# A change to a kernel

A Trainium2 kernel in raw Bass. Each change is traced through the code before it is run; then its result is given, and at the end why.

## The inputs

From the reference program:

~~~python
kernel_name = 'mk_flamingo_gated_d1_seqx_r4_667d55'
~~~

The reference program's inputs, by name, type and shape:

~~~text
x: float32 [8, 112, 256]
ctx_1024: float32 [8, 375, 256]
g_xattn: float32 [1]
g_ffn: float32 [1]
L0_xattn_Wq: float32 [256, 256]
L0_xattn_bq: float32 [256]
L0_xattn_Wk: float32 [256, 256]
L0_xattn_bk: float32 [256]
L0_xattn_Wv: float32 [256, 256]
L0_xattn_bv: float32 [256]
L0_xattn_Wo: float32 [256, 256]
L0_xattn_bo: float32 [256]
L0_ffn_gate_w: float32 [256, 8]
L0_ffn_gate_b: float32 [8]
L0_ffn_sw1: float32 [1, 256, 512]
L0_ffn_sb1: float32 [1, 512]
L0_ffn_sw2: float32 [1, 256, 256]
L0_ffn_sb2: float32 [1, 256]
L0_ffn_rw1: float32 [8, 256, 512]
L0_ffn_rb1: float32 [8, 512]
L0_ffn_rw2: float32 [8, 256, 256]
L0_ffn_rb2: float32 [8, 256]
~~~

## The kernel

This version passes the check below. Parts that the changes do not touch are left out, as marked.

~~~python
from contextlib import ExitStack
import concourse.bass as bass
from concourse import mybir
BF16 = mybir.dt.bfloat16
I32 = mybir.dt.int32
U32 = mybir.dt.uint32
F32 = mybir.dt.float32
F32R = mybir.dt.float32r
ALU = mybir.AluOpType
ACT = mybir.ActivationFunctionType
AX = mybir.AxisListType
B, S, D = 8, 112, 256
HEADS, HD = 16, 16
KC = D // 128
TOK = B * S
HALF = TOK // 2
G = 4
NG = HEADS // G
E = 9
ER = 8
F = 256
PIECES = 3
PW = 512
EPS = 1e-5
NEG = -1e30
LEAST = -3e38
PART = 128
TOP = 2
NT = TOP * TOK // PART + ER - 1
POOL_SUMS = (0, 3, 6)
XG = 4
NV = 4
def block_kernel(nc, x, ctxT, wqT, wkT, wvT, woT, bqk, bvo, gates, gate_w, gate_b, w_all, b_routed,
                 b1_shared, b2_shared, out):
    with ExitStack() as ctx:
        def sb(name, shape, dt=F32, scope=ctx):
            return scope.enter_context(nc.sbuf_tensor(name, shape, dt))
        def sem(name):
            return ctx.enter_context(nc.semaphore(name))
# ... lines 40 to 49 left out
        att = ctx.enter_context(ExitStack())
        qT = sb("qT", [128, KC, TOK], scope=att)
        kT = sb("kT", [128, KC, TOK], scope=att)
        wv_sb = sb("wv_sb", [128, KC, D], scope=att)
        wo_sb = sb("wo_sb", [128, KC, D], scope=att)
# ... lines 55 to 70 left out
        wk_sb = sb("wk_sb", [128, KC, D], scope=early)
        ctxT_sb = sb("ctxT_sb", [128, KC, TOK], scope=early)
        xhatT = sb("xhatT", [128, KC, HALF], scope=early)
        early.close()
        pT_sb = sb("pT_sb", [S, 2, G, S], scope=att)
# ... lines 76 to 95 left out
        both = sb("both", [S, 2 * B, ER], BF16)
        rank = sb("rank", [S, B, ER])
        before = sb("before", [S, S], BF16)
# ... lines 99 to 146 left out
        route = ctx.enter_context(ExitStack())
        x2T_hi = sb("x2T_hi", [128, KC, TOK], F32R, scope=route)
        x2T = sb("x2T", [128, KC, TOK], scope=route)
        x2T_lo = sb("x2T_lo", [128, KC, TOK], F32R, scope=route)
        g_sh = x2T
        gs_hi = sb("gs_hi", [128, KC, TOK], F32R, scope=route)
        gs_lo = sb("gs_lo", [128, KC, TOK], F32R, scope=route)
        abu = sb("abu", [128, 3 * HALF], scope=route)
        a_sh = [abu[:, 0:HALF], x2n_all[:, 0:HALF]]
        b_sh = [abu[:, HALF:2 * HALF], x2n_all[:, HALF:2 * HALF]]
        u_sh = [abu[:, 2 * HALF:3 * HALF], x2n_all[:, 2 * HALF:3 * HALF]]
        slot_hot = sb("slot_hot", [S, TOP * B, PART], F32R, scope=route)
        tile_val = sb("tile_val", [S, TOP * B, NV, NT], F32R, scope=route)
# ... lines 160 to 162 left out
        x_rows = nc.dram_tensor("x_rows", [TOK, D], F32, kind="Internal").ap()
        y_rows = nc.dram_tensor("y_rows", [TOP * TOK + NT * PART, D], F32, kind="Internal").ap()
        bank = [ctx.enter_context(nc.psum_tensor(f"bank{n}", [128, 512], F32)) for n in range(8)]
        def grid(t, p, n, w):
            return t[0:p, 0:n * w].rearrange("p (n w) -> p n w", n=n)
# ... lines 168 to 206 left out
        s_fc = sem("expert_consts_ready")
        s_x2hi, s_x2t32 = sem("x2T_hi_ready"), sem("x2T_ready")
        s_xr, s_hot, s_pos, s_cnt = sem("x_rows_stored"), sem("hot_ready"), sem("pos_ready"), sem("counts_ready")
        s_te, s_eh = sem("tile_experts_ready"), sem("e_hot_ready")
# ... lines 211 to 223 left out
        s_chain = sem("router_step")
        s_x2t, s_x2lo = sem("x2n_transposed"), sem("x2T_lo_ready")
        s_lg = sem("logits_ready")
        s_gexp = sem("gate_exp_ready")
# ... lines 228 to 233 left out
        def head_rows(h):
            return slice(HD * (h % 8), HD * (h % 8) + HD)
        @block.sync
        def _(sp):
            def load_x(n):
                half = slice(n * B // 2, (n + 1) * B // 2)
                sp.dma_start(x_sb[:, half, :], x[:, half, :]).then_inc(s_x[n], 16)
            def load_ctx(n):
                half = slice(n * HALF, (n + 1) * HALF)
                sp.dma_start(ctxT_sb[:, :, half], ctxT[:, :, half]).then_inc(s_ctx[n], 16)
            load_ctx(0)
# ... lines 245 to 254 left out
            def load_keys(p, h):
                g = h // G
                sp.dma_start(k_diag[head_rows(h), g::2, h % G, bass.ds(p % 2 * 2, 2), :],
                             kT[head_rows(h), :, bass.ds(p * (2 * S), 2 * S)]).then_inc(s_kd[g], 16)
            def load_weights(e, j):
                sp.wait_ge(s_wlo, PIECES * (e - 1) + j + 1)
                sp.dma_start(raw[:, j, :], w_all[bass.ds(PIECES * e + j, 1)].rearrange("a p n -> (a p) n"))\
                    .then_inc(s_raw[j], 16)
            def load_ahead(p, first=False, more=True):
                for b in range(2):
                    for g in range(NG):
                        if g:
                            load_weights(2 * p + 1 + b, g - 1)
                        if more and b == 0:
                            for h in (2 * g, 2 * g + 1):
                                if h % G == 0:
                                    if not first:
                                        sp.wait_ge(s_sc, NG * (2 * p - 1) + h // G + 3)
                                    sp.wait_ge(s_kd[h // G], 16 * G * (p + 1))
                                load_keys(p + 1, h)
# ... lines 275 to 294 left out
                sp.dma_start(x_rows.rearrange("(b s) d -> s b d", s=S)[:, half, :], x2n[:, half, :])\
                    .then_inc(s_xr, 16)
            sp.wait_ge(s_brow, 2)
            sp.wait_ge(s_fc, 1)
            sp.dma_start(bias[0:ER, :].bitcast(F32), b_hi[:, :].bitcast(F32)).then_inc(s_bias, 16)
            sp.dma_start(bias[ER:2 * ER, :].bitcast(F32), b_lo[:, :].bitcast(F32)).then_inc(s_bias, 16)
            for n in range(2):
                sp.wait_ge(s_yw[n], 16 * ((NT + 1 - n) // 2))
            for b in range(B):
                sp.dma_start(y_back[:, :, b, :],
                             y_rows[0:TOP * TOK, :].rearrange("(k b s) d -> s k b d", k=TOP, s=S)[:, :, b, :])\
                    .then_inc(s_yback[b], 16)
            for b in range(B):
                sp.wait_ge(s_fin[b], 1)
                sp.dma_start(out[b], acc[:, b, :]).then_inc(s_out, 16)
            sp.wait_ge(s_out, 16 * B)
        @block.gpsimd
        def _(pool):
            nc.gpsimd.memset(ident[:, :], 0.0).then_inc(s_const, 1)
            nc.gpsimd.memset(mask[:, :], 0.0).then_inc(s_const, 1)
            pool.wait_ge(s_const, 2)
            nc.gpsimd.affine_select(out=ident[:, :], in_=ident[:, :], compare_op=ALU.not_equal, fill=1.0,
                                    base=0, pattern=[[-1, 128]], channel_multiplier=1).then_inc(s_const, 1)
            nc.gpsimd.affine_select(out=mask[:, :], in_=mask[:, :], compare_op=ALU.is_ge, fill=NEG,
                                    base=0, pattern=[[-1, S]], channel_multiplier=1).then_inc(s_const, 1)
            nc.gpsimd.memset(k_diag[:, :, :, :, :], 0.0).then_inc(s_zero, 1)
            nc.gpsimd.memset(v_pad[:, :, :, :, :], 0.0).then_inc(s_const, 1)
            def split(e, j):
                    at = bass.ds(PW * (PIECES * e + j), PW)
                    pool.wait_ge(s_whi, PIECES * e + j + 1)
                    nc.gpsimd.tensor_tensor(w_lo[:, at], raw[:, j, :], w_hi[:, at], ALU.subtract)\
                        .then_inc(s_wlo, 1)
            def shift(b, g):
                pool.wait_ge(s_mk, NG * b + g + 1)
                nc.gpsimd.tensor_tensor(sc_sb[:, g % 2, :, :], sc_sb[:, g % 2, :, :],
                                        rowmax[:, g % 2, :].unsqueeze(2).to_broadcast([S, G, S]), ALU.subtract)\
                    .then_inc(s_sh, 1)
            with pool.Fori(0, B, 2) as b:
                for n in range(2):
                    for g in range(NG):
                        shift(b + n, g)
                        if g:
                            split(b + n, g - 1)
            for j in range(PIECES):
                split(E - 1, j)
            pool.wait_ge(s_wlo, PIECES * E)
            pool.wait_ge(s_x2, B)
            nc.gpsimd.memset(bias[:, :].bitcast(F32), 0.0).then_inc(s_fc, 1)
            small = dict(allow_small_or_imprecise_dtypes=True)
            nc.gpsimd.iota(rank[:, :, :], pattern=[[0, B], [1, ER]], base=-ER, channel_multiplier=0, **small)
            nc.gpsimd.iota(iota_j[:, :, :], pattern=[[0, ER], [PART, 7]], base=0, channel_multiplier=0, **small)
            nc.gpsimd.iota(iota_t[:, :, :], pattern=[[1, NT], [0, ER]], base=0, channel_multiplier=0, **small)
            nc.gpsimd.iota(iota_tok[:, :], pattern=[[1, NT]], base=0, channel_multiplier=0, **small)
            nc.gpsimd.iota(iota_p[:, :], pattern=[[1, PART]], base=0, channel_multiplier=0, **small)
            nc.gpsimd.iota(row8[:, :], pattern=[[0, 1]], base=0, channel_multiplier=1, **small).then_inc(s_fc, 1)
            nc.gpsimd.iota(dump[:, :], pattern=[[-PART, NT]], base=-TOP * TOK, channel_multiplier=-1, **small)
            nc.gpsimd.iota(vals[:, :, 1], pattern=[[S, TOP * B]], base=0, channel_multiplier=1, **small)
            nc.gpsimd.memset(vals[:, :, 0], 1.0)
            nc.gpsimd.memset(ones_b[:, :], 1.0)
            nc.gpsimd.memset(both[:, 0:B, :], 0.0)
            nc.gpsimd.memset(before[:, :], 1.0)
            nc.gpsimd.memset(less[:, :, :], 1.0).then_inc(s_fc, 1)
            pool.wait_ge(s_fc, 3)
            nc.gpsimd.affine_select(out=before[:, :], in_=before[:, :], compare_op=ALU.is_gt, fill=0.0,
                                    base=0, pattern=[[1, S]], channel_multiplier=-1)
            nc.gpsimd.affine_select(out=less[:, :, :], in_=less[:, :, :], compare_op=ALU.is_gt, fill=0.0,
                                    base=0, pattern=[[1, ER], [-1, ER]], channel_multiplier=0).then_inc(s_fc, 1)
            for n in range(2):
                for k in range(KC):
                    at = slice(n * HALF, (n + 1) * HALF)
                    pool.wait_ge(s_x2t32, 2 * n + k + 1)
                    pool.wait_ge(s_x2hi, 2 * n + k + 1)
                    nc.gpsimd.tensor_tensor(x2T_lo[:, k, at], x2T[:, k, at], x2T_hi[:, k, at], ALU.subtract)\
                        .then_inc(s_x2lo, 1)
            for n in range(2):
                for m in range(KC):
                    t = 2 * n + m
                    a, b, u, at = a_sh[t % 2], b_sh[t % 2], u_sh[t % 2], slice(n * HALF, (n + 1) * HALF)
                    pool.wait_ge(s_aa, t + 1)
                    nc.gpsimd.tensor_tensor(u, u, a, ALU.mult).then_inc(s_pu, 1)
                    pool.wait_ge(s_bb, t + 1)
                    pool.wait_ge(s_pu, t + 1)
                    nc.gpsimd.tensor_tensor(g_sh[:, m, at], u, b, ALU.mult).then_inc(s_gs, 1)
            def gather(t):
                if t >= XG:
                    pool.wait_ge(s_xtp, t - XG + 1)
                nc.gpsimd.indirect_dma_start(
                    xg[:, t % XG, :], None, x_rows, bass.IndirectOffsetOnAxis(ap=tok_i[:, t:t + 1], axis=0),
                    bounds_check=TOK - 1).then_inc(s_xg[t % XG], 16)
            def scatter(t):
                pool.wait_ge(s_yo, t + 1)
                nc.gpsimd.indirect_dma_start(
                    y_rows, bass.IndirectOffsetOnAxis(ap=row_i[:, t:t + 1], axis=0), ye[:, t % 2, :], None,
                    bounds_check=TOP * TOK + NT * PART - 1).then_inc(s_yw[t % 2], 16)
            pool.wait_ge(s_idx, 1)
            pool.wait_ge(s_xr, 32)
            pool.wait_ge(s_us, 8)
            for t in range(NT + XG + 1):
                if t < NT:
                    gather(t)
                if t > XG:
                    scatter(t - XG - 1)
            pool.wait_ge(s_xs, B)
            for n, b in enumerate(POOL_SUMS):
                pool.wait_ge(s_yback[b], 16)
                nc.gpsimd.tensor_tensor(acc[:, b, :], y_back[:, 0, b, :], y_back[:, 1, b, :], ALU.add)\
                    .then_inc(s_psum, 1)
                pool.wait_ge(s_psum, n + 1)
                nc.gpsimd.tensor_tensor(acc[:, b, :], acc[:, b, :], x_sb[:, b, :], ALU.add).then_inc(s_fin[b], 1)
        @block.tensor
        def _(pe):
            def keep_clock(n, ps=bank[7]):
                for _ in range(n):
                    nc.tensor.matmul(ps[:, 0:256], ident[:, :], ident[:, :].unsqueeze(1).to_broadcast([128, 2, 128]),
                                     start=True, stop=True)
            def project(ps, w, rhs, m, n):
                for k in range(KC):
                    last = nc.tensor.matmul(ps[:, 0:HALF], w[:, k, m * 128:(m + 1) * 128],
                                            rhs[:, k, n * HALF:(n + 1) * HALF], start=(k == 0), stop=(k == KC - 1))
                return last
            def keys(n):
                pe.wait_ge(s_ctx[n], 16)
                if n:
                    pe.wait_ge(s_xts, KC)
                for m in range(KC):
                    project(bank[2 * n + m], wk_sb, ctxT_sb, m, n).then_inc(s_k, 1)
            def turn_xhat(n):
                for b in range(4 * n, 4 * n + 4):
                    pe.wait_ge(s_xh, b + 1)
                    for k in range(KC):
                        mm = nc.tensor.transpose(bank[2 * n + 2 + k][:, (b % 4) * S:(b % 4 + 1) * S],
                                                 xhat[:, b, k * 128:(k + 1) * 128], ident[0:S, 0:S])
                mm.then_inc(s_xt, 1)
            def queries(n):
                pe.wait_ge(s_xts, KC * (n + 1))
                for m in range(KC):
                    if n:
                        pe.wait_ge(s_kt, KC + m + 1)
                    project(bank[4 - 2 * n + m], wq_sb, xhatT, m, 0).then_inc(s_q, 1)
            def values(p):
                if p >= 2:
                    pe.wait_ge(s_vs, p - 1)
                for b in (2 * p, 2 * p + 1):
                    for k in range(KC):
                        mm = nc.tensor.matmul(bank[6 + p % 2][0:S, (b % 2) * D:(b % 2 + 1) * D],
                                              ctxT_sb[:, k, b * S:(b + 1) * S], wv_sb[:, k, :],
                                              start=(k == 0), stop=(k == KC - 1))
                mm.then_inc(s_v, 1)
            pe.wait_ge(s_const, 3)
            keep_clock(4)
            pe.wait_ge(s_wk, 16)
            keys(0)
# ... lines 447 to 452 left out
            def scores(b, g, first):
                if g % 2 == 0:
                    pe.wait_ge(s_qn[g // 2], b + 1)
                pe.wait_ge(s_kd[g % 2], 16 * G * (b // 2 + 1))
                if not (first and g < 2):
                    pe.wait_ge(s_mk, NG * b + g - 1)
                nc.tensor.matmul(sc_ps[g % 2], q_now[:, g // 2, :],
                                 k_diag[:, g, :, bass.ds(b % 4, 1), :].rearrange("p h o s -> p h (o s)"),
                                 start=True, stop=True).then_inc(s_sc, 1)
            def turn(b, g, first):
                pe.wait_ge(s_ex, NG * b + g + 1)
                if not (first and g < 2):
                    pe.wait_ge(s_pts, NG * b + g - 1)
                for h in range(G):
                    mm = nc.tensor.transpose(pT_ps[g % 2][:, h, :], probs[:, g, h, :], ident[0:S, 0:S])
                mm.then_inc(s_pt, 1)
# ... lines 469 to 481 left out
            def turn_rsum(b, first):
                pe.wait_ge(s_re, b + 1)
                if not first:
                    pe.wait_ge(s_rts, b)
                for k in range(KC):
                    mm = nc.tensor.transpose(rT_ps[:, k, :],
                                             rexp[:, 8 * k:8 * k + 8, :].rearrange("p a d -> p (a d)"),
                                             ident[0:S, 0:S])
                mm.then_inc(s_rt, 1)
            def out_proj(b, first):
                pe.wait_ge(s_on, b + 1)
                if first:
                    pe.wait_ge(s_wo, 16)
                    pe.wait_ge(s_vs, B // 2)
                else:
                    pe.wait_ge(s_yb, b)
                for k in range(KC):
                    mm = nc.tensor.matmul(y_ps, oT_sb[:, k, :], wo_sb[:, k, :], start=(k == 0), stop=(k == KC - 1))
                mm.then_inc(s_y, 1)
            def attend(i, now=True, more=True, last=True, second=False, third=False):
                for g in range(NG):
                    if now and g:
                        scores(i, g, False)
                    if not now and g == 1:
                        keep_clock(4)
                    if last and g == 1:
                        out_proj(i - 2, third)
                    turn(i - 1, g, second)
                    if g:
                        pv(i - 1, g - 1, second)
                turn_rsum(i - 1, second)
                if more:
                    scores(i + 1, 0, False)
                pv(i - 1, NG - 1, second)
            pe.wait_ge(s_kt, KC)
            scores(0, 0, True)
            keys(1)
            pe.wait_ge(s_qt, KC)
            turn_xhat(1)
            scores(0, 1, True)
            scores(0, 2, True)
            queries(1)
            scores(0, 3, True)
            values(2)
            values(3)
            pe.wait_ge(s_qt, 2 * KC)
            scores(1, 0, False)
            attend(1, last=False, second=True)
            attend(2, third=True)
            with pe.Fori(3, B - 1) as i:
                attend(i)
            attend(B - 1, more=False)
            attend(B, now=False, more=False)
            keep_clock(2)
            out_proj(B - 1, False)
            pe.wait_ge(s_pts, NG * B)
            def turn_x2(b):
                pe.wait_ge(s_xh, B + b + 1)
                for k in range(KC):
                    mm = nc.tensor.transpose(bank[2 * (b // 4) + k][:, (b % 4) * S:(b % 4 + 1) * S],
                                             x2n[:, b, k * 128:(k + 1) * 128], ident[0:S, 0:S])
                return mm
            def logits(b):
                pe.wait_ge(s_x2t32, KC * (b // 4 + 1))
                for k in range(KC):
                    mm = nc.tensor.matmul(lg_ps[:, b, :], x2T[:, k, b * S:(b + 1) * S], gw_sb[:, k, :],
                                          start=False, stop=(b == B - 1 and k == KC - 1))
                return mm
            for b in range(4):
                mm = turn_x2(b)
            mm.then_inc(s_x2t, 1)
            keep_clock(2)
            pe.wait_ge(s_gl, 32)
            pe.wait_ge(s_yb, B)
            nc.tensor.matmul(lg_ps, ident[0:1, 0:1].to_broadcast([1, S]),
                             gb_row[:, :].unsqueeze(1).to_broadcast([1, B, ER]), start=True, stop=False)
            for b in range(4):
                logits(b)
            for b in range(4, B):
                mm = turn_x2(b)
            mm.then_inc(s_x2t, 1)
            keep_clock(2)
            for b in range(4, B):
                mm = logits(b)
            mm.then_inc(s_lg, 1)
            SHARED = (E - 1) * PIECES * PW
            def shared_up(n, between=None):
                pe.wait_ge(s_x2lo, 2 * (n + 1))
                for m in range(KC):
                    for half in range(2):
                        if between and m and half:
                            between()
                        if n == 0:
                            pe.wait_ge(s_x2hi, 4)
                        else:
                            pe.wait_ge(s_bb if half else s_aa, m + 1)
                        for k in range(KC):
                            at = SHARED + k * PW + half * F + m * 128
                            terms = ((w_hi, x2T_hi), (w_hi, x2T_lo), (w_lo, x2T_hi))
                            for i, (w, xt) in enumerate(terms):
                                mm = nc.tensor.matmul(bank[2 * m + half][:, 0:HALF], w[:, at:at + 128],
                                                      xt[:, k, n * HALF:(n + 1) * HALF],
                                                      start=(k == 0 and i == 0), stop=(k == KC - 1 and i == 2))
                        mm.then_inc(s_us, 1)
            def count_pairs():
                pe.wait_ge(s_fc, 4)
                pe.wait_ge(s_hot, 1)
                for b in range(B):
                    mm = nc.tensor.matmul(cnt_ps, ones_b[:, :], both[:, B + b, :], start=(b == 0), stop=(b == B - 1))
                mm.then_inc(s_cnt, 1)
                nc.tensor.matmul(pos_ps, before[:, :], both[:, B:, :], start=True, stop=False)
                for back in range(1, B):
                    mm = nc.tensor.matmul(pos_ps, ones_b[:, 0:S], both[:, B - back:2 * B - back, :],
                                          start=False, stop=(back == B - 1))
                mm.then_inc(s_pos, 1)
            pe.wait_ge(s_wlo, PIECES * E)
            shared_up(0, between=count_pairs)
            shared_up(1)
            def shared_down(n):
                pe.wait_ge(s_gsl, 2 * (n + 1))
                for p in (2 * n, 2 * n + 1):
                    if p == 3:
                        pe.wait_ge(s_idx, 1)
                    for b in (2 * p, 2 * p + 1):
                        ps = bank[4 + p][0:S, (b % 2) * D:(b % 2 + 1) * D]
                        t = slice(b * S, (b + 1) * S)
                        for k in range(KC):
                            at = SHARED + KC * PW + k * D
                            terms = ((gs_hi, w_hi), (gs_hi, w_lo), (gs_lo, w_hi))
                            for i, (g, w) in enumerate(terms):
                                mm = nc.tensor.matmul(ps, g[:, k, t], w[:, at:at + D],
                                                      start=(k == 0 and i == 0), stop=(k == KC - 1 and i == 2))
                    mm.then_inc(s_ys, 1)
            pe.wait_ge(s_slot, 1)
            shared_down(0)
            pe.wait_ge(s_tv, 2)
            for kb in range(TOP * B):
                mm = nc.tensor.matmul(map_ps, slot_hot[:, kb, :], tile_val[:, kb, :, :],
                                      start=(kb == 0), stop=(kb == TOP * B - 1))
            mm.then_inc(s_map, 1)
            shared_down(1)
            def split_product(ps, par, sel, parts_hi, parts_lo, col, width, bias_at):
                nc.tensor.matmul(ps, sel[:, par, :].to_broadcast([128, 128]), bias[:, bias_at:bias_at + width],
                                 start=True, stop=False)
                for k in range(KC):
                    rh = w_hi[:, bass.ds(col + k * width, width)]
                    rl = w_lo[:, bass.ds(col + k * width, width)]
                    nc.tensor.matmul(ps, parts_hi[:, par, k, :], rh, start=False, stop=False)
                    nc.tensor.matmul(ps, parts_hi[:, par, k, :], rl, start=False, stop=False)
                    mm = nc.tensor.matmul(ps, parts_lo[:, par, k, :], rh, start=False, stop=(k == KC - 1))
                return mm
            def turn_x(t, n, first):
                par = n % 2
                pe.wait_ge(s_xg[n], (t // XG + 1) * 16)
                if not first:
                    pe.wait_ge(s_xtl, t - 1)
                for k in range(KC):
                    mm = nc.tensor.transpose(xt_ps[par][:, k, :], xg[:, n, k * 128:(k + 1) * 128], ident[:, :])
                mm.then_inc(s_xtp, 1)
            def up(t, par, col, first):
                pe.wait_ge(s_xtl, t + 1)
                if not first:
                    pe.wait_ge(s_gg, t - 1)
                split_product(h_ps[par][:, :], par, sel_up, xT_hi, xT_lo, col, 2 * F, 0).then_inc(s_h, 1)
            def turn_g(t, par, first):
                pe.wait_ge(s_gg, t + 1)
                if not first:
                    pe.wait_ge(s_gtl, t - 1)
                for k in range(2):
                    mm = nc.tensor.transpose(gt_ps[par][:, k, :], gg[:, par, k * 128:(k + 1) * 128], ident[:, :])
                mm.then_inc(s_gt, 1)
            def down(t, par, col, first):
                pe.wait_ge(s_gtl, t + 1)
                if not first:
                    pe.wait_ge(s_yo, t - 1)
                split_product(ye_ps[par][:, 0:D], par, sel_down, gT_hi, gT_lo, col + 2 * PW, D, 2 * F).then_inc(s_ye, 1)
            def column(t):
                return pe.value_load(tile_col[0:1, bass.ds(t, 1)], min_val=0, max_val=(ER - 1) * PIECES * PW)
            def tile_step(t, n, at, first=False, second=False, third=False, more=True):
                par = n % 2
                if more:
                    turn_x(t + 1, (n + 1) % XG, first)
                up(t, par, at[n] if n in at else column(t), first or second)
                if more and n + 1 < XG:
                    at[n + 1] = column(t + 1)
# ... lines 667 to 670 left out
                if not (first or second):
                    down(t - 2, par, at[n - 2] if n - 2 in at else column(t - 2), third)
            keep_clock(3, bank[1])
            pe.wait_ge(s_bias, 32)
            pe.wait_ge(s_te, 2)
            turn_x(0, 0, True)
            keep_clock(1, bank[1])
            at = {0: column(0)}
            tile_step(0, 0, at, first=True)
# ... lines 680 to 692 left out
        def _(act):
# ... lines 694 to 696 left out
            def root(lo, hi, nth):
                act.wait_ge(s_stats, nth)
                nc.scalar.activation(std[:, lo:hi], std[:, lo:hi], ACT.Sqrt).then_inc(s_std, 1)
            root(0, B // 2, 1)
            act.wait_ge(s_bqk, 16)
            def take_keys(n):
                for m in range(KC):
                    act.wait_ge(s_k, 2 * n + m + 1)
                    nc.scalar.activation(kT[:, m, n * HALF:(n + 1) * HALF], bank[2 * n + m][:, 0:HALF], ACT.Identity,
                                         bias=bqk_sb[:, 1, m:m + 1]).then_inc(s_kt, 1)
            def take_xhatT(n):
                act.wait_ge(s_xt, n + 1)
                if n:
                    act.wait_ge(s_q, KC)
                for k in range(KC):
                    nc.scalar.activation(xhatT[:, k, :], bank[2 * n + 2 + k][:, 0:HALF],
                                         ACT.Copy).then_inc(s_xts, 1)
            def take_queries(b, k, first=False):
                if not first:
                    act.wait_ge(s_sc, NG * (b - 1) + 2 * k + 2)
                nc.scalar.activation(q_now[:, k, :], qT[:, k, bass.ds(b * S, S)], ACT.Copy).then_inc(s_qn[k], 1)
            def take_qT(n):
                for m in range(KC):
                    if n == 0 and m:
                        act.wait_ge(s_qt, 1)
                        take_queries(0, 0, first=True)
                    act.wait_ge(s_q, 2 * n + m + 1)
                    nc.scalar.activation(qT[:, m, n * HALF:(n + 1) * HALF], bank[4 - 2 * n + m][:, 0:HALF],
                                         ACT.Identity, bias=bqk_sb[:, 0, m:m + 1]).then_inc(s_qt, 1)
            def take_values(b):
                for par in range(2):
                    ins = nc.scalar.activation(
                        v_pad[:, :, par, par, :],
                        v_sb[:, bass.ds(b, 1), :].rearrange("p o (a q d) -> p (o a) q d", q=2, d=HD)[:, :, par, :],
                        ACT.Copy)
                ins.then_inc(s_vp, 1)
            def exps(b, g, first):
                act.wait_ge(s_sh, NG * b + g + 1)
                if not first:
                    act.wait_ge(s_pt, NG * (b - 1) + g + 1)
                    act.wait_ge(s_sum, NG * (b - 1) + g + 1)
                nc.scalar.activation(probs[:, g, :, :], sc_sb[:, g % 2, :, :], ACT.Exp, scale=HD ** -0.5)\
                    .then_inc(s_ex, 1)
            def take_pT(b, g, first):
                act.wait_ge(s_pt, NG * b + g + 1)
                if not (first and g < 2):
                    act.wait_ge(s_pv, NG * b + g - 1)
                nc.scalar.activation(pT_sb[:, g % 2, :, :], pT_ps[g % 2], ACT.Copy).then_inc(s_pts, 1)
            def round_weights(e, j):
                act.wait_ge(s_raw[j], 16 * (e + 1))
                nc.scalar.activation(w_hi[:, bass.ds(PW * (PIECES * e + j), PW)], raw[:, j, :], ACT.Copy)\
                    .then_inc(s_whi, 1)
            def take_rT(b, first):
                act.wait_ge(s_rt, b + 1)
                if not first:
                    act.wait_ge(s_on, b)
                nc.scalar.activation(rT_sb[:, :, :], rT_ps, ACT.Copy).then_inc(s_rts, 1)
            def attend(i, now=True, before=True, more=True, first=False, second=False):
                for g in range(NG):
                    if before:
                        take_pT(i - 1, g, second)
                    if g == NG - 1 and before:
                        take_rT(i - 1, second)
                    if g == 0 and before:
                        exps(i - 1, NG - 1, second)
                    if g and now:
                        exps(i, g - 1, first)
                    if g >= 2 and more:
                        take_queries(i + 1, g - 2)
                    if g < PIECES:
                        round_weights(i, g)
                if before:
                    act.wait_ge(s_pv, NG * i)
                if now:
                    take_values(i)
            take_keys(0)
            root(B // 2, B, 2)
            take_xhatT(0)
            act.wait_ge(s_gates, 16)
            nc.scalar.activation(tanh_gate[:, :], gate_cols[:, :], ACT.Tanh).then_inc(s_tg, 1)
            take_qT(0)
            act.wait_ge(s_qt, KC)
            take_queries(0, 1, first=True)
            take_keys(1)
            take_xhatT(1)
            exps(0, 0, True)
            round_weights(0, 0)
            exps(0, 1, True)
            round_weights(0, 1)
            take_queries(1, 0)
            take_qT(1)
            exps(0, 2, True)
            round_weights(0, 2)
            take_queries(1, 1)
            act.wait_ge(s_vs, B // 2)
            act.wait_ge(s_const, 5)
            act.wait_ge(s_qt, 2 * KC)
            take_values(0)
            attend(1, second=True)
            with act.Fori(2, B - 1) as i:
                attend(i)
            attend(B - 1, more=False)
            attend(B, now=False, more=False)
            nc.scalar.preload_act_table(ACT.Sqrt)
            root(0, B - 1, 3)
            def take_x2T(n):
                act.wait_ge(s_x2t, n + 1)
                for k in range(KC):
                    src, at = bank[2 * n + k][:, 0:HALF], slice(n * HALF, (n + 1) * HALF)
                    nc.scalar.activation(x2T[:, k, at], src, ACT.Copy).then_inc(s_x2t32, 1)
            def round_x2T(n):
                for k in range(KC):
                    src, at = bank[2 * n + k][:, 0:HALF], slice(n * HALF, (n + 1) * HALF)
                    nc.scalar.activation(x2T_hi[:, k, at], src, ACT.Copy).then_inc(s_x2hi, 1)
            take_x2T(0)
            root(B - 1, B, 4)
            round_x2T(0)
            take_x2T(1)
            nc.scalar.preload_act_table(ACT.Exp)
            round_x2T(1)
            act.wait_ge(s_b, 48)
            nc.scalar.activation(b1s_half[:, :], b1s[:, 0:KC], ACT.Copy, scale=0.5).then_inc(s_tha, 1)
            act.wait_ge(s_gexp, 1)
            nc.scalar.activation(pg[:, :, :], pg[:, :, :], ACT.Exp).then_inc(s_gexp, 1)
            act.wait_ge(s_tha, 1)
            def shared_parts(t):
                m, a, b, u = t % 2, a_sh[t % 2], b_sh[t % 2], u_sh[t % 2]
                act.wait_ge(s_us, 2 * t + 1)
                if t == 1:
                    act.wait_ge(s_xr, 32)
                if t >= 2:
                    act.wait_ge(s_gs, t - 1)
                nc.scalar.activation(b, bank[2 * m][:, 0:HALF], ACT.Tanh, bias=b1s_half[:, m:m + 1],
                                     scale=0.5).then_inc(s_tha, 1)
                nc.scalar.activation(a, bank[2 * m][:, 0:HALF], ACT.Identity, bias=b1s_half[:, m:m + 1],
                                     scale=0.5)
                act.wait_ge(s_tha, t + 2)
                nc.scalar.activation(u, b, ACT.Copy, bias=1.0).then_inc(s_aa, 1)
                act.wait_ge(s_us, 2 * t + 2)
                act.wait_ge(s_aa, t + 1)
                nc.scalar.activation(b, bank[2 * m + 1][:, 0:HALF], ACT.Identity,
                                     bias=b1s[:, KC + m:KC + m + 1]).then_inc(s_bb, 1)
            def shared_high(t):
                m, at = t % 2, slice(t // 2 * HALF, (t // 2 + 1) * HALF)
                act.wait_ge(s_gs, t + 1)
                nc.scalar.activation(gs_hi[:, m, at], g_sh[:, m, at], ACT.Copy).then_inc(s_gsh, 1)
            shared_parts(0)
            for t in range(1, 4):
                shared_parts(t)
                shared_high(t - 1)
            shared_high(3)
            def take_x(t, par, first):
                act.wait_ge(s_xtp, t + 1)
                if not first:
                    act.wait_ge(s_h, t - 1)
                nc.scalar.activation(xT_hi[:, par, :, :], xt_ps[par], ACT.Copy).then_inc(s_xth, 1)
            def tanh_a(t, par, first):
                act.wait_ge(s_h, t + 1)
                if not first:
                    act.wait_ge(s_ug, t - 1)
                nc.scalar.activation(th[:, par, :], h_ps[par][:, 0:F], ACT.Tanh, scale=0.5).then_inc(s_th, 1)
            def take_g(t, par, first):
                act.wait_ge(s_gt, t + 1)
                if not first:
                    act.wait_ge(s_ye, t - 1)
                nc.scalar.activation(gT_hi[:, par, :, :], gt_ps[par], ACT.Copy).then_inc(s_gth, 1)
            def weigh(t, par, first):
                act.wait_ge(s_ye, t + 1)
                if not first:
                    act.wait_ge(s_yw[par], (t // 2) * 16)
                nc.scalar.activation(ye[:, par, :], ye_ps[par][:, 0:D], ACT.Copy, scale=slot_w[:, bass.ds(t, 1)])\
                    .then_inc(s_yo, 1)
            def tile_step(t, par, first=False, second=False, third=False, fourth=False, more=True, now=True):
                if now:
                    if more:
                        take_x(t + 1, 1 - par, first)
                    tanh_a(t, par, first or second)
                if not first:
                    take_g(t - 1, 1 - par, second or third)
                if not (first or second):
                    weigh(t - 2, par, third or fourth)
            act.wait_ge(s_idx, 1)
# ... lines 879 to 892 left out
        def _(dve):
            def variances(lo, hi, before):
                for b in range(lo, hi):
                    dve.wait_ge(s_st, before + b - lo + 1)
                    nc.vector.bn_aggr(meanvar[:, b, :], stats[:, b, :]).then_inc(s_st2, 1)
                dve.wait_ge(s_st2, before + hi - lo)
                nc.vector.tensor_scalar(std[:, lo:hi], meanvar[:, lo:hi, 1], EPS, None, ALU.add).then_inc(s_stats, 1)
            def inverses(lo, hi, nth):
                dve.wait_ge(s_std, nth)
                nc.vector.reciprocal(rstd[:, lo:hi], std[:, lo:hi]).then_inc(s_rstd, 1)
                dve.wait_ge(s_rstd, nth)
            def scale(src, dst, lo, hi):
                for b in range(lo, hi):
                    nc.vector.tensor_scalar(dst[:, b, :], src[:, b, :], meanvar[:, b, 0:1], rstd[:, b:b + 1],
                                            ALU.subtract, ALU.mult).then_inc(s_xh, 1)
# ... lines 908 to 917 left out
            def add_bv(p):
                dve.wait_ge(s_v, p + 1)
                nc.vector.tensor_tensor(v_sb[:, 2 * p:2 * p + 2, :], grid(bank[6 + p % 2], S, 2, D),
                                        bvo_sb[:, 0:1, :].to_broadcast([S, 2, D]), ALU.add).then_inc(s_vs, 1)
            def mask_scores(g):
                for h in range(G):
                    ins = nc.vector.tensor_tensor_reduce(
                        out=sc_sb[:, g % 2, h, :], in0=sc_ps[g % 2][:, h, :], in1=mask[:, :], scale=1.0,
                        scalar=LEAST, op0=ALU.add, op1=ALU.max, accum_out=rowmax[:, g % 2, h:h + 1])
                ins.then_inc(s_mk, 1)
            def sum_probs(b, g):
                dve.wait_ge(s_ex, NG * b + g + 1)
                nc.vector.tensor_reduce(sums[:, G * g:G * g + G], probs[:, g, :, :], AX.X, ALU.add)\
                    .then_inc(s_sum, 1)
            def recip_sums(b, first):
                dve.wait_ge(s_sum, NG * (b + 1))
                nc.vector.reciprocal(rsum[:, :], sums[:, :]).then_inc(s_rs, 1)
            def spread_sums(b, first):
                dve.wait_ge(s_rs, b + 1)
                if not first:
                    dve.wait_ge(s_rt, b)
                nc.vector.tensor_copy(rexp[:, :, :], rsum[:, :].unsqueeze(2).to_broadcast([S, HEADS, HD]))\
                    .then_inc(s_re, 1)
            def norm_outputs(b, first):
                dve.wait_ge(s_rts, b + 1)
                dve.wait_ge(s_pv, NG * (b + 1))
                if not first:
                    dve.wait_ge(s_y, b)
                nc.vector.tensor_tensor(oT_sb[:, :, :], oT_ps, rT_sb[:, :, :], ALU.mult).then_inc(s_on, 1)
            def add_bo(b):
                dve.wait_ge(s_y, b + 1)
                nc.vector.tensor_tensor(y_sb[:, :], y_ps, bvo_sb[:, 1, :], ALU.add).then_inc(s_yb, 1)
            def residual(b):
                dve.wait_ge(s_yb, b + 1)
                xb = x_sb[:, bass.ds(b, 1), :].rearrange("p o d -> p (o d)")
                nc.vector.scalar_tensor_tensor(out=xb, in0=y_sb[:, :], scalar=tanh_gate[0:S, 0:1], in1=xb,
                                               op0=ALU.mult, op1=ALU.add).then_inc(s_x2, 1)
            def take_stats(b):
                at = bass.ds(b, 1)
                dve.wait_ge(s_x2, b + 1)
                nc.vector.bn_stats(stats[:, at, :].rearrange("p o d -> p (o d)"),
                                   x_sb[:, at, :].rearrange("p o d -> p (o d)")).then_inc(s_st, 1)
            def attend(i, now=True, before=True, last=True, first=False, second=False):
                for g in range(NG):
                    if now:
                        dve.wait_ge(s_sc, NG * i + g + 1)
                    if g == 2 and before:
                        spread_sums(i - 1, second)
                    if now and g >= 2:
                        sum_probs(i, g - 2)
                    elif before and g < 2:
                        sum_probs(i - 1, g + 2)
                    if now:
                        mask_scores(g)
                    if g == 1 and before:
                        recip_sums(i - 1, second)
                    if g == 2 and last:
                        add_bo(i - 2)
                    if g == 3 and last:
                        residual(i - 2)
                if now and before:
                    norm_outputs(i - 1, second)
                if last:
                    take_stats(i - 2)
            dve.wait_ge(s_tg, 1)
            dve.wait_ge(s_const, 4)
            add_bv(0)
            add_bv(1)
            for g in range(NG):
                dve.wait_ge(s_sc, g + 1)
                if g >= 2:
                    sum_probs(0, g - 2)
                mask_scores(g)
            add_bv(2)
            add_bv(3)
            attend(1, last=False, second=True)
            with dve.Fori(2, B) as i:
                attend(i)
            attend(B, now=False)
            variances(0, B - 1, B)
            norm_outputs(B - 1, False)
            inverses(0, B - 1, 3)
            scale(x_sb, x2n, 0, 4)
            add_bo(B - 1)
            residual(B - 1)
            take_stats(B - 1)
            variances(B - 1, B, 2 * B - 1)
            scale(x_sb, x2n, 4, B - 1)
            inverses(B - 1, B, 4)
            scale(x_sb, x2n, B - 1, B)
            dve.wait_ge(s_b, 48)
            nc.vector.tensor_copy(b_hi[:, :], b_raw[:, :]).then_inc(s_brow, 1)
            dve.wait_ge(s_brow, 1)
            nc.vector.tensor_tensor(b_lo[:, :], b_raw[:, :], b_hi[:, :], ALU.subtract).then_inc(s_brow, 1)
            steps = [0]
            def step(ins):
                steps[0] += 1
                ins.then_inc(s_chain, 1)
                dve.wait_ge(s_chain, steps[0])
            def over_e(t):
                return t.unsqueeze(2).to_broadcast([S, B, ER])
            dve.wait_ge(s_fc, 4)
            step(nc.vector.tensor_scalar(late[:, 0:1], row8[:, :], ER - 0.5, -float(ER), ALU.is_ge, ALU.mult))
            step(nc.vector.tensor_tensor(row8[:, :], row8[:, :], late[:, 0:1], ALU.add))
            dve.wait_ge(s_lg, 1)
            step(nc.vector.tensor_reduce(gsum[:, :], lg_ps, AX.X, ALU.max))
            nc.vector.tensor_tensor(pg[:, :, :], lg_ps, over_e(gsum[:, :]), ALU.subtract).then_inc(s_gexp, 1)
            dve.wait_ge(s_gexp, 2)
            step(nc.vector.scalar_tensor_tensor(out=eq[:, :, :], in0=pg[:, :, :], scalar=1.0, in1=rank[:, :, :],
                                                op0=ALU.is_equal, op1=ALU.mult))
            step(nc.vector.tensor_reduce(first[:, :], eq[:, :, :], AX.X, ALU.min))
            step(nc.vector.tensor_tensor(hot[:, 0, :, :], eq[:, :, :], over_e(first[:, :]), ALU.is_equal))
            step(nc.vector.scalar_tensor_tensor(out=pg2[:, :, :], in0=hot[:, 0, :, :], scalar=-4.0,
                                                in1=pg[:, :, :], op0=ALU.mult, op1=ALU.add))
            step(nc.vector.tensor_reduce(top[:, 1, :], pg2[:, :, :], AX.X, ALU.max))
            step(nc.vector.tensor_tensor(eq[:, :, :], pg2[:, :, :], over_e(top[:, 1, :]), ALU.is_equal))
            step(nc.vector.tensor_tensor(eq[:, :, :], eq[:, :, :], rank[:, :, :], ALU.mult))
            step(nc.vector.tensor_reduce(first[:, :], eq[:, :, :], AX.X, ALU.min))
            step(nc.vector.tensor_tensor(hot[:, 1, :, :], eq[:, :, :], over_e(first[:, :]), ALU.is_equal))
            nc.vector.tensor_tensor(both[:, B:, :], hot[:, 0, :, :], hot[:, 1, :, :], ALU.add).then_inc(s_hot, 1)
            step(nc.vector.tensor_reduce(gsum[:, :], pg[:, :, :], AX.X, ALU.add))
            step(nc.vector.reciprocal(top[:, 0, :], gsum[:, :]))
            step(nc.vector.tensor_tensor(top[:, 1, :], top[:, 1, :], top[:, 0, :], ALU.mult))
            KB = TOP * B
            top16 = top[:, :, :].rearrange("p k b -> p (k b)")
            step(nc.vector.tensor_copy(top_hi[:, :], top16))
            nc.vector.tensor_copy(vals[:, :, 2], top_hi[:, :].bitcast(F32))
            nc.vector.tensor_tensor(vals[:, :, 3], top16, top_hi[:, :].bitcast(F32), ALU.subtract)
            def shared_low(t):
                m, at = t % 2, slice(t // 2 * HALF, (t // 2 + 1) * HALF)
                dve.wait_ge(s_gsh, t + 1)
                nc.vector.tensor_tensor(gs_lo[:, m, at], g_sh[:, m, at], gs_hi[:, m, at], ALU.subtract)\
                    .then_inc(s_gsl, 1)
            dve.wait_ge(s_cnt, 1)
            step(nc.vector.tensor_tensor(cnt_gt[:, :, :], iota_j[:, :, :],
                                         cnt_ps.unsqueeze(2).to_broadcast([128, ER, 7]), ALU.is_lt))
            step(nc.vector.tensor_reduce(tiles[:, :], cnt_gt[:, :, :], AX.X, ALU.add))
            step(nc.vector.tensor_tensor(t_less[:, :, :], less[:, :, :],
                                         tiles[:, :].unsqueeze(1).to_broadcast([128, ER, ER]), ALU.mult))
            step(nc.vector.tensor_reduce(tile0[:, :], t_less[:, :, :], AX.X, ALU.add))
            dve.wait_ge(s_pos, 1)
            step(nc.vector.scalar_tensor_tensor(out=slots[:, :, :],
                                                in0=tile0[0:S, :].unsqueeze(1).to_broadcast([S, B, ER]),
                                                scalar=float(PART), in1=pos_ps, op0=ALU.mult, op1=ALU.add))
            for k in range(TOP):
                last = nc.vector.tensor_tensor(slot_e[:, k, :, :], hot[:, k, :, :], slots[:, :, :], ALU.mult)
            step(last)
            nc.vector.tensor_reduce(slot[:, :], slot_e[:, :, :, :].rearrange("p k b e -> p (k b) e"), AX.X, ALU.add)\
                .then_inc(s_slot, 1)
            dve.wait_ge(s_slot, 1)
            step(nc.vector.tensor_scalar(slot_ti[:, :], slot[:, :], PART / 2 - 0.5, 1.0 / PART, ALU.subtract, ALU.mult))
            step(nc.vector.tensor_copy(slot_t[:, :], slot_ti[:, :]))
            step(nc.vector.scalar_tensor_tensor(out=slot_p[:, :], in0=slot_t[:, :], scalar=-float(PART),
                                                in1=slot[:, :], op0=ALU.mult, op1=ALU.add))
            step(nc.vector.tensor_tensor(eq_t[:, :, :], iota_tok[:, :].unsqueeze(1).to_broadcast([S, KB, NT]),
                                         slot_t[:, :].unsqueeze(2).to_broadcast([S, KB, NT]), ALU.is_equal))
            nc.vector.tensor_tensor(tile_val[:, :, :, :], eq_t[:, :, :].unsqueeze(2).to_broadcast([S, KB, NV, NT]),
                                    vals[:, :, :].unsqueeze(3).to_broadcast([S, KB, NV, NT]), ALU.mult).then_inc(s_tv, 1)
            shared_low(0)
            shared_low(1)
            nc.vector.tensor_tensor(slot_hot[:, :, :], iota_p[:, :].unsqueeze(1).to_broadcast([S, KB, PART]),
# ... lines 1079 to 1088 left out
            step(nc.vector.tensor_copy(smap[:, :, :], map_ps))
            nc.vector.tensor_scalar(late[:, :], smap[:, 1, :], TOK - 0.5, -float(TOK), ALU.is_ge, ALU.mult)
            step(nc.vector.scalar_tensor_tensor(out=empty[:, :], in0=smap[:, 0, :], scalar=1.0, in1=dump[:, :],
                                                op0=ALU.subtract, op1=ALU.mult))
# ... lines 1093 to 1103 left out
            def add_shared(b):
                at = bass.ds(b * D, D)
                nc.vector.scalar_tensor_tensor(out=x_flat[:, at], in0=x2n_all[0:S, at], scalar=tanh_gate[0:S, 1:2],
                                               in1=x_flat[:, at], op0=ALU.mult, op1=ALU.add).then_inc(s_xs, 1)
            def take_x(t, par, first):
                if not first:
                    dve.wait_ge(s_h, t - 1)
                nc.vector.tensor_copy(sel_up[:, par, :], e_hot[:, bass.ds(t, 1)])
                dve.wait_ge(s_xth, t + 1)
                nc.vector.tensor_tensor(xT_lo[:, par, :, :], xt_ps[par], xT_hi[:, par, :, :], ALU.subtract)\
                    .then_inc(s_xtl, 1)
            def gate(t, par, first):
                dve.wait_ge(s_th, t + 1)
                nc.vector.scalar_tensor_tensor(out=ug[:, par, :], in0=th[:, par, :], scalar=1.0,
                                               in1=h_ps[par][:, 0:F], op0=ALU.add, op1=ALU.mult).then_inc(s_ug, 1)
                dve.wait_ge(s_ug, t + 1)
                if not first:
                    dve.wait_ge(s_gt, t - 1)
                nc.vector.scalar_tensor_tensor(out=gg[:, par, :], in0=ug[:, par, :], scalar=0.5,
                                               in1=h_ps[par][:, F:2 * F], op0=ALU.mult, op1=ALU.mult).then_inc(s_gg, 1)
            def take_g(t, par, first=False):
                if not first:
                    dve.wait_ge(s_ye, t - 1)
                nc.vector.tensor_copy(sel_down[:, par, :], e_hot[:, bass.ds(t, 1)])
                dve.wait_ge(s_gth, t + 1)
                nc.vector.tensor_tensor(gT_lo[:, par, :, :], gt_ps[par], gT_hi[:, par, :, :], ALU.subtract)\
                    .then_inc(s_gtl, 1)
            def tile_step(t, par, first=False, second=False, third=False, more=True):
                if more:
                    take_x(t + 1, 1 - par, first)
                gate(t, par, first or second)
                if not first:
                    take_g(t - 1, 1 - par, second or third)
# ... lines 1137 to 1156 left out
def kernel(**inputs):
# ... lines 1158 to 1160 left out
    def rows(a):
        return np.ascontiguousarray(a.reshape(KC, 128, -1).transpose(1, 0, 2))
# ... lines 1163 to 1166 left out
    w2 = w2.reshape(E, 1, KC, 128, D).transpose(0, 1, 3, 2, 4).reshape(E, 1, 128, KC * D)
    ctx = a["ctx_1024"][:, :S, :].transpose(2, 0, 1).reshape(D, TOK)
    arrays = {
        "x": np.ascontiguousarray(a["x"].transpose(1, 0, 2)),
# ... lines 1171 to 1184 left out
    aps = [nc.dram_tensor(f"in_{n}", v.shape, F32, kind="ExternalInput").ap() for n, v in arrays.items()]
    out = nc.dram_tensor("out", (B, S, D), F32, kind="ExternalOutput").ap()
# ... lines 1187 to 1190 left out
~~~

## The check

Each version is built for the chip and then run in the instruction-level simulator with its race detector on. The run must end, and the outputs must be finite and agree with the reference within bounds. A version can fail by a data race, a semaphore race, a deadlock, NaN or inf, wrong values, a read of memory that it has not written, or a refusal by the build. The simulator fills memory that was never written with NaN and refuses most reads of bytes that still belong to an earlier tile.

## Change 1, to the kernel above

~~~diff
--- before.py
+++ after.py
@@ -362,7 +362,7 @@
             for n in range(2):
                 for k in range(KC):
                     at = slice(n * HALF, (n + 1) * HALF)
-                    pool.wait_ge(s_x2t32, 2 * n + k + 1)
+                    pool.wait_ge(s_x2t32, KC * (n + 1))
                     pool.wait_ge(s_x2hi, 2 * n + k + 1)
                     nc.gpsimd.tensor_tensor(x2T_lo[:, k, at], x2T[:, k, at], x2T_hi[:, k, at], ALU.subtract)\
                         .then_inc(s_x2lo, 1)
@@ -555,13 +555,12 @@
             pe.wait_ge(s_yb, B)
             nc.tensor.matmul(lg_ps, ident[0:1, 0:1].to_broadcast([1, S]),
                              gb_row[:, :].unsqueeze(1).to_broadcast([1, B, ER]), start=True, stop=False)
-            for b in range(4):
-                logits(b)
+            logits(0)
+            logits(1)
             for b in range(4, B):
                 mm = turn_x2(b)
             mm.then_inc(s_x2t, 1)
-            keep_clock(2)
-            for b in range(4, B):
+            for b in range(2, B):
                 mm = logits(b)
             mm.then_inc(s_lg, 1)
             SHARED = (E - 1) * PIECES * PW
@@ -801,10 +800,11 @@
             root(0, B - 1, 3)
             def take_x2T(n):
                 act.wait_ge(s_x2t, n + 1)
-                for k in range(KC):
+                for k in range(1 if n else KC):
                     src, at = bank[2 * n + k][:, 0:HALF], slice(n * HALF, (n + 1) * HALF)
                     nc.scalar.activation(x2T[:, k, at], src, ACT.Copy).then_inc(s_x2t32, 1)
             def round_x2T(n):
+                act.wait_ge(s_x2t32, KC * (n + 1))
                 for k in range(KC):
                     src, at = bank[2 * n + k][:, 0:HALF], slice(n * HALF, (n + 1) * HALF)
                     nc.scalar.activation(x2T_hi[:, k, at], src, ACT.Copy).then_inc(s_x2hi, 1)
@@ -1005,6 +1005,8 @@
             scale(x_sb, x2n, 4, B - 1)
             inverses(B - 1, B, 4)
             scale(x_sb, x2n, B - 1, B)
+            dve.wait_ge(s_x2t, 2)
+            nc.vector.tensor_copy(x2T[:, 1, HALF:TOK], bank[3][:, 0:HALF]).then_inc(s_x2t32, 1)
             dve.wait_ge(s_b, 48)
             nc.vector.tensor_copy(b_hi[:, :], b_raw[:, :]).then_inc(s_brow, 1)
             dve.wait_ge(s_brow, 1)
~~~

### Trace

1. The hunks, in order.
- Pool, `x2T_lo` loop: the wait on `s_x2t32` changes from `2 * n + k + 1` (1, 2, 3, 4) to `KC * (n + 1)` (2, 2, 4, 4).
- PE: `logits(0)` and `logits(1)` run before `turn_x2(4..7)`, and `logits(2..7)` after it. The `keep_clock(2)` on bank 7 between them goes. Touches `lg_ps`, banks 2 and 3, `s_x2t`, `s_lg`.
- ACT `take_x2T`: for n=1 only k=0 (bank 2) is copied.
- ACT `round_x2T`: new wait `s_x2t32 >= KC * (n + 1)`.
- DVE, after the last `scale`: wait `s_x2t >= 2`, copy bank 3 columns 0:448 to `x2T[:, 1, HALF:TOK]`, increment `s_x2t32`.

2. Totals of `s_x2t32`. ACT adds 2 in `take_x2T(0)` and 1 in `take_x2T(1)`; DVE adds 1. The total is 4, as before. The printed waits ask for 2 or 4 only: Pool 2, 2, 4, 4; ACT 2 and 4; `logits(b)` 2 for b<4 and 4 for b>=4. No printed wait for 1 or 3 remains.

3. Can DVE's increment stand in for one of ACT's first two, so that a wait for 2 passes with `x2T[:, 1, 0:HALF]` unwritten? DVE waits `s_x2t >= 2`. PE's second increment of `s_x2t` sits on the last transpose of `turn_x2(7)`. Before it in program order stands `logits(0)` with `pe.wait_ge(s_x2t32, KC * (b // 4 + 1))`, that is 2. At that time only ACT can have incremented, so ACT's two copies are complete. DVE's increment is therefore always at least the third. Every wait for 2, on Pool, PE and ACT alike, is met by the same two increments.

4. The waits for 4. ACT's third increment and DVE's increment may arrive in either order. A wait for 4 needs both, so neither order lets a reader through early. The absence of a wait for 3 matters here: Pool's old n=1, k=0 wait would have been ambiguous, and the diff raised it to 4.

5. Does the new data reach each reader?
- `logits(4..7)` wait for 4, so DVE's write is seen.
- Pool at n=1 waits for 4 and also for `s_x2hi >= 3` and 4.
- `round_x2T(1)` reads PSUM, not `x2T`, and waits for 4.
- Columns: `slice(HALF, TOK)` is 448:896, exactly the range of n=1, k=1, and the source is `bank[2*1+1]` = bank 3. The omitted ACT copy is replaced exactly.
- `logits(2)` and `logits(3)` read columns 224:448, from the first half, and wait for 2.

6. Bank conflicts. DVE reads bank 3 while ACT may read bank 2 in `take_x2T(1)`: different banks. ACT next reads bank 3 in `round_x2T(1)`, after `s_x2t32 >= 4`, which includes DVE's completion. The new ACT wait closes the ACT/DVE pair that the Trainium skill's PSUM page counts as a collision even for two reads. On the PE side, the transposes into bank 3 are complete at `s_x2t` 2. The next PE write to bank 3 is `shared_up(0)`, m=1, half=1, after `s_x2hi >= 4` and after `logits(4)` waited for 4.

7. `logits(2)` and `logits(3)` now write `lg_ps` while DVE reads bank 3 and ACT reads bank 2. Could `lg_ps` be in one of those banks? Its definition is left out. Banks 2 and 3 have 64 free columns, just B*ER, so the question is real. In the passing kernel the `lg_ps` group was opened with `start=True` before `turn_x2(4..7)`, whose transposes into banks 2 and 3 are fresh starts that would clear the bits of the bank; the logits of b=4..7 would then lose the gate bias. `keep_clock(2)` with `start=True` rules out bank 7 in the same way. Banks 0 and 1 are ruled out because `logits(0..3)` already ran beside ACT's `round_x2T(0)` reads. The wait `s_yb >= B` before the opening matmul fits a bank shared with `y_ps`. So `lg_ps` is clear of banks 2 and 3.

8. Accumulation. The opening matmul has `start=True`, every logits matmul `start=False`, and stop falls on b=7, k=1 as before. The per-b terms keep their order. The removed `keep_clock` wrote scratch columns of bank 7 that no printed later line reads as data, and it carried no wait.

9. DVE as a new writer of `x2T`, which lies over freed `att` memory. Who touched those bytes last, and does DVE know?
- PE: `s_x2t >= 2` covers everything before it on PE, whose matmuls complete in program order.
- ACT: its attention work and `take_x2T(0)` reach DVE through PE's wait for `s_x2t32 >= 2`; ACT's queue is strict FIFO.
- Pool `shift`: ACT waited on `s_sh` for every head group, and that passes along the same path.
- SP's `load_keys`: PE waited on `s_kd` in `scores`.
- DVE's own late uses (`y_sb`, `oT_sb`) were waited for through `s_yb`, `s_x2` or PE.
ACT's earlier copy to these bytes stood behind no further printed wait except `root(B - 1, B, 4)`, whose `s_stats` comes from DVE itself. The ordering is equally strong.

10. Deadlock. DVE stops at `s_x2t >= 2` after `scale(x_sb, x2n, B - 1, B)`, so `s_xh` is already 16 and `turn_x2(7)` is served. PE needs `s_gl` 32, `s_yb` 8 (DVE, already issued) and `s_x2t32` 2 (ACT). ACT needs `s_x2t` 1, which follows `scale` of b=0..3. `root(B - 1, B, 4)` needs `s_stats` 4, issued before DVE's `inverses(B - 1, B, 4)`. `round_x2T(0)` waits on ACT's own two increments, already made. `round_x2T(1)` waits on DVE, which needs nothing from it. SP's `s_brow` wait is merely delayed and stands after the `x_rows` stores. No cycle.

11. Operand legality. `tensor_copy` on VectorE reads fp32 from PSUM with one tensor input and writes fp32 SBUF on 128 partitions from 0; 448 columns are 1792 bytes, inside one bank. No space changes. The value is a plain fp32 copy, so `x2T` minus `x2T_hi` is unchanged in meaning.

12. Later overwriting of `x2T` as `g_sh` by Pool: Pool itself waited for `s_x2t32` 4 in the `x2T_lo` loop, and PE's logits precede its `shared_up` increments that lead to `s_aa`. The DVE write cannot land late.

13. Weighing. No fault was found. The riskiest new access is DVE's read of bank 3 against ACT's `round_x2T(1)` and the shared count on `s_x2t32`; `act.wait_ge(s_x2t32, KC * (n + 1))` closes the first, and `logits(0)` standing before `turn_x2(4..7)`, with printed waits for 2 or 4 only, closes the second. The remaining doubt is in left-out lines that might wait on `s_x2t32`. The forecast is a pass.

Verdict before the run: it passes the check (chance of passing: 90 in 100).

### Result

The version passed the check.

## Why change 1 passed

A near version failed with a data race:

~~~text
PsumBankConflict: PSUM bank conflict (core 0): Activation READ(bank3) and the earlier DVE READ(bank3) both use PSUM bank 3, partitions 0-31, and nothing orders them: the earlier instruction is DVE instruction #389 and engine Activation is only synchronized with DVE instructions through #388.
Prior Instruction I-2838 : DVE TensorCopy wait:S[x2n_transposed]>=2 out=[dt.float32@x2T_set+1344:[[1792, 128], [1, 448]]] in=[dt.float32@bank3_set:[[512, 128], [1, 448]]]  update:S[x2T_ready]++1
[cut]
~~~

From that version to this one:

~~~diff
--- before.py
+++ after.py
@@ -363,5 +363,5 @@
                 for k in range(KC):
                     at = slice(n * HALF, (n + 1) * HALF)
-                    pool.wait_ge(s_x2t32, 2 * n + k + 1)
+                    pool.wait_ge(s_x2t32, KC * (n + 1))
                     pool.wait_ge(s_x2hi, 2 * n + k + 1)
                     nc.gpsimd.tensor_tensor(x2T_lo[:, k, at], x2T[:, k, at], x2T_hi[:, k, at], ALU.subtract)\
@@ -805,4 +805,5 @@
                     nc.scalar.activation(x2T[:, k, at], src, ACT.Copy).then_inc(s_x2t32, 1)
             def round_x2T(n):
+                act.wait_ge(s_x2t32, KC * (n + 1))
                 for k in range(KC):
                     src, at = bank[2 * n + k][:, 0:HALF], slice(n * HALF, (n + 1) * HALF)
~~~

The easiest place to break is bank 3. DVE's new `tensor_copy` reads `bank[3][:, 0:HALF]`, and `round_x2T(1)` at k=1 makes ACT read the same columns. Without the new wait in `round_x2T`, both can start once `s_x2t` reaches 2.

In the kernel before the change, ACT made both reads itself, in its own queue. With the read moved to DVE, only `act.wait_ge(s_x2t32, KC * (n + 1))` orders the pair. At n=1 it asks for 4, and ACT's own copies give 3, so DVE's increment must have arrived.

The near version lacks that wait. Its message names the pair: DVE TensorCopy I-2838, instruction #389, and an Activation read of bank 3, with ACT "only synchronized with DVE instructions through #388". The rule is in the message and on the Trainium skill's PSUM page: two engines on one bank and quadrant collide, even when both only read.

The near version also kept Pool's wait for 3 at n=1, k=0, which DVE's increment could help to meet. The message does not speak of it, and that wait alone is not run.

With every wait asking for 2 or 4, the shared count is safe because `logits(0)` waits for 2 before `turn_x2(4..7)` lets `s_x2t` reach 2. DVE's increment is therefore at least the third.

On a chip. No chip run of this version is shown, and a pass in the simulator leaves that open.

The trace in hindsight. The forecast was right. Step 6 decided it, by naming the ACT and DVE reads of bank 3 and the wait that orders them; steps 3 and 4 closed the shared count. Step 7 inferred the place of `lg_ps` from the passing kernel, as its definition is left out. Step 6's "next PE write to bank 3" also rests on the unseen places of `cnt_ps` and `pos_ps`, and step 9 on an unseen memory layout. The pass settles for the simulator the doubt about left-out waits on `s_x2t32`. The near run confirms the bank 3 hazard, but not step 4's remark on Pool's old wait for 3, since two hunks differ and the message names only the bank.

To carry over. When one of several PSUM copies moves to another engine, check every later read of that bank by the old engine, since its queue order no longer covers the pair. Recheck each intermediate value of the semaphore that both engines now raise.
